# A change to a kernel

A Trainium2 kernel in raw Bass. Each change is traced through the code before it is run; then its result is given, and at the end why.

## The inputs

From the reference program:

~~~python
kernel_name = 'mk_recurrent_d1_jaxref_r4_dbd21a'
_drawn_inputs = setup_inputs
def setup_inputs(seed: int=0):
    np.random.seed(seed)
    _w = jnp.asarray
    def _L0_attn_setup():
        import jax, jax.numpy as jnp
        import numpy as np
        K_FACTOR = 0.5
        key = jax.random.key(seed)
        k1, k2, k3, k4 = jax.random.split(key, 4)
        B, S, H, I = (1, 512, 1024, 2752)
        x = jax.random.normal(k1, (B, S, H), dtype=jnp.float32)
        w_gate = jax.random.normal(k2, (I, H), dtype=jnp.float32) * 0.02
        w_up = jax.random.normal(k3, (I, H), dtype=jnp.float32) * 0.02
        w_down = jax.random.normal(k4, (H, I), dtype=jnp.float32) * 0.02
        return {'x': x, 'w_gate': w_gate, 'w_up': w_up, 'w_down': w_down}
    _L0_attn_in = _L0_attn_setup()
    def _L0_ffn_setup():
        import jax, jax.numpy as jnp
        import numpy as np
        D = 1024
        F = 2752
        B, S = (4, 512)
        key = jax.random.key(seed)
        k_x, k_g, k_u, k_d = jax.random.split(key, 4)
        scale = 0.02
        return {'x': jax.random.normal(k_x, (B, S, D), dtype=jnp.float32), 'W_gate': jax.random.normal(k_g, (F, D), dtype=jnp.float32) * scale, 'W_up': jax.random.normal(k_u, (F, D), dtype=jnp.float32) * scale, 'W_down': jax.random.normal(k_d, (D, F), dtype=jnp.float32) * scale}
    _L0_ffn_in = _L0_ffn_setup()
    _d = {'L0_attn_x': _L0_attn_in['x'], 'L0_attn_w_gate': _L0_attn_in['w_gate'], 'L0_attn_w_up': _L0_attn_in['w_up'], 'L0_attn_w_down': _L0_attn_in['w_down'], 'L0_ffn_W_gate': _L0_ffn_in['W_gate'], 'L0_ffn_W_up': _L0_ffn_in['W_up'], 'L0_ffn_W_down': _L0_ffn_in['W_down']}
    _x0 = _d['L0_attn_x']
    _d['L0_attn_x'] = jax.random.normal(jax.random.fold_in(jax.random.key(seed), 1), (4, 512, 1024), dtype=_x0.dtype)
    del _x0
    return _d
def setup_inputs(seed=0):
    import zlib
    import numpy as np
    out = dict(_drawn_inputs(seed))
    spreads = {}
    factors = {}
    for name, (base, spread) in spreads.items():
        noise = np.random.default_rng([zlib.crc32(name.encode()), seed]).standard_normal(out[name].shape)
        drawn = base * np.exp(spread * noise) if base else spread * noise
        out[name] = jnp.asarray(drawn.astype(out[name].dtype))
    for name, factor in factors.items():
        out[name] = (out[name] * factor).astype(out[name].dtype)
    return out
~~~

## The kernel

This version passes the check below. Parts that the changes do not touch are left out, as marked.

~~~python
from contextlib import ExitStack
import concourse.bass as bass
from concourse import mybir
F32 = mybir.dt.float32
F32R = mybir.dt.float32r
U32 = mybir.dt.uint32
I16 = mybir.dt.int16
BF16 = mybir.dt.bfloat16
ALU = mybir.AluOpType
ACT = mybir.ActivationFunctionType
P = 128
TOKENS = 2048
H = 1024
I = 2752
K_ZERO = int(0.5 * I)
EPS = 1e-5
TB = 512
# ... lines 18 to 32 stand in the diff
ROUNDS = 31
THREES = 5
BITS_B = NJ + THREES
BITS_D = ROUNDS - BITS_B
DVE_ROWS = 2
ACT_ROWS = NT - DVE_ROWS
# ... lines 39 to 48 stand in the diff
    names = iter(range(100))
    with ExitStack() as ctx:
        place = [base]
        def at(name, words_shape, dt, offset):
            return nc.alloc_sbuf_tensor_at(name, [P, *words_shape], dt, offset=offset)
        def take(nbytes):
            got = place[0]
            place[0] += -(-nbytes // 32) * 32
            assert place[0] <= nc.sbuf_usable_end, place[0]
            return got
        def sem(name):
            return ctx.enter_context(nc.semaphore(name))
        xn_at = take(2 * KC * TB * 4)
        xnT = at("xnT", [2, KC, TB], F32R, xn_at)
        hid_ring = at("hid_ring", [RING, 2, TB], F32R, xn_at)
        key_buf = at("key_buf", [NJ * TB], F32, take(NJ * TB * 4))
# ... lines 65 to 71 stand in the diff
        x_res = hid_buf[:, NT * H:2 * NT * H].rearrange("p (t h) -> p t h", t=NT)
        ring_at = take(RING * 2 * H * 4)
        w_hi = [at(f"w_hi{q}", [H], F32R, ring_at + q * 8 * H) for q in range(RING)]
        w_lo = [at(f"w_lo{q}", [H], F32R, ring_at + q * 8 * H + 4 * H) for q in range(RING)]
        w_raw = [at(f"w_raw{q}", [H], F32, ring_at + q * 8 * H + 4 * H) for q in range(RING)]
        ranks = at("ranks", [I], I16, take(2 * I))
        signs = at("signs", [I], BF16, take(2 * I))
        ident = at("ident", [P], F32, take(4 * P))
        def small(name, shape, dt=F32):
# ... lines 81 to 95 left out
        limits = small("limits", [NT])
# ... lines 97 to 100 left out
        ps = ctx.enter_context(nc.psum_tensor("ps", [P, 8, TB], F32))
        landed = [sem(f"landed{q}") for q in range(RING)]
# ... lines 103 to 109 stand in the diff
        xn_turned = sem("xn_turned")
        xn_hi = sem("xn_hi")
        xn_ready = sem("xn_ready")
        a_mm = sem("a_mm")
        a_silu = sem("a_silu")
        a_prod = sem("a_prod")
        a_free = sem("a_free")
        b_silu = sem("b_silu")
        b_free = sem("b_free")
        hid_hi = sem("hid_hi")
        hid_lo = sem("hid_lo")
# ... lines 121 to 124 left out
        ha_odd = sem("ha_odd")
        ad_mm = sem("ad_mm")
        ad_free = sem("ad_free")
        out_ready = sem("out_ready")
        stored = sem("stored")
        sel_init = sem("sel_init")
        sel_step = sem("sel_step")
        cand_ready = sem("cand_ready")
# ... lines 133 to 140 left out
        consts = sem("consts")
        hid_used = tiles_done
        block = ctx.enter_context(nc.Block())
# ... lines 144 to 177 stand in the diff
                pe.wait_ge(lo_ready, n + 1)
            def down(b, m, j, q, hid_n, mm, order=range(NT), bank_free=None):
                weights(b * TILES + m)
                pe.wait_ge(hid_lo, hid_n + 1)
                s = q[1]
                q = q[0]
                last = j == NJ - 1
                for t in order:
                    for semaphore, value in bank_free(t) if bank_free else ():
# ... lines 187 to 192 stand in the diff
                    for half in range(2):
                        pe.matmul(ps[:, 2 * t + half, :], hi, w_lo[q][:, half * TB:(half + 1) * TB],
# ... lines 195 to 203 stand in the diff
                pe.wait_ge(xn_normed, b * NT + NT)
                for k in range(KC):
                    pe.wait_ge(ad_free, b * NT + (k // 2 + 1))
# ... lines 207 to 251 stand in the diff
                with pe.Fori(1, LOOP4) as i:
                    for r in range(RING):
                        down(b, i * RING + (BD0 + r), None, (r, r), b * (2 * NJ) + i * RING + r, bd_mm)
                for j in range(LOOP4 * RING, NJ):
                    down(b, BD0 + j, j, (j % RING, j % RING), b * (2 * NJ) + j, bd_mm)
                pe.wait_ge(masked, b * NT + NT)
# ... lines 258 to 267 stand in the diff
                    return [(ha_even, b * (NJ // 2) + turns), (ha_odd, b * (NJ // 2) + turns)]
                down(b, AD0, 0, (2, 0), b * (2 * NJ) + NJ, ad_mm, order=(3, 0, 1, 2), bank_free=after_turn)
                for j in range(1, RING):
                    down(b, AD0 + j, j, ((j + 2) % RING, j % RING), b * (2 * NJ) + (NJ + j), ad_mm)
                with pe.Fori(1, LOOP4) as i:
                    for r in range(RING):
                        down(b, i * RING + (AD0 + r), None, ((r + 2) % RING, r), b * (2 * NJ) + i * RING + (NJ + r), ad_mm)
                for j in range(LOOP4 * RING, NJ):
# ... lines 276 to 286 stand in the diff
                    if t > DVE_ROWS:
                        act.wait_ge(act_counted, n * ACT_ROWS + (t - DVE_ROWS))
                    act.activation(signs[:, :], keys[:, t, :], ACT.Sign, bias=cand_f[:, t:t + 1], scale=-1.0,
                                   accum_out=counts[:, t:t + 1]).then_inc(act_counted, 1)
# ... lines 291 to 340 stand in the diff
                        hid_split((r + 3) % RING, hid_b[:, bass.ds(i * RING + (r + 3), 1), :].rearrange("p o n -> p (o n)"))
# ... lines 342 to 351 stand in the diff
                            act.wait_ge(found_ready, b + 1)
                        act.wait_ge(signs_used, b * NT + (t + 1))
                        act.activation(signs[:, :], keys[:, t, :], ACT.Sign, bias=found_f[:, t:t + 1], scale=-1.0,
                                       accum_out=sign_sum[:, t:t + 1]).then_inc(signed, 1)
                for t in range(NT):
                    if t < NT - 1:
                        act.wait_ge(bd_mm, b * (NT - 1) + (t + 1))
                    else:
                        act.wait_ge(tiles_done, b * TILES + (AD0 + RING))
# ... lines 361 to 367 stand in the diff
                        hid_split(c, hid_a[:, c, :])
                act.wait_ge(ha_even, b * (NJ // 2) + NJ // 2)
# ... lines 370 to 420 stand in the diff
            dve.sem_inc(signs_used, 1)
            dve.wait_ge(consts, 2)
            NORM_STEPS = 4 + 9
            def norm(n):
                done = [0]
                def step(ins):
# ... lines 427 to 434 stand in the diff
                dve.memset(var[:, :], EPS)
                for t in range(NT):
                    ins = dve.bn_aggr(mean_var[:, t, :], stats[:, t, :, :])
                step(ins)
                step(dve.tensor_tensor(var[:, :], mean_var[:, :, 1], var[:, :], ALU.add))
                step(dve.tensor_scalar(rstd[:, :].bitcast(U32), var[:, :].bitcast(U32), -0.5, float(0x5F3759DF), ALU.mult, ALU.add))
                for _ in range(3):
                    step(dve.scalar_tensor_tensor(out=newton[:, :], in0=rstd[:, :], scalar=-0.5, in1=var[:, :], op0=ALU.mult, op1=ALU.mult))
# ... lines 443 to 445 left out
                for t in range(NT):
                    dve.tensor_scalar(prods[:, t, 0:H], prods[:, t, 0:H], mean_var[:, t, 0:1], rstd[:, t:t + 1],
                                      ALU.subtract, ALU.mult).then_inc(xn_normed, 1)
            ROUND_STEPS = DVE_ROWS + 3
            def search_round(n):
                for t in range(DVE_ROWS):
                    if t > 0:
                        dve.wait_ge(sel_step, n * ROUND_STEPS + t)
                    dve.tensor_scalar(ranks[:, :], keys[:, t, :], cand_f[:, t:t + 1], 0.0, ALU.is_lt, ALU.add,
                                      accum_out=counts[:, t:t + 1]).then_inc(sel_step, 1)
                base = n * ROUND_STEPS
                dve.wait_ge(sel_step, base + DVE_ROWS)
                dve.wait_ge(act_counted, n * ACT_ROWS + ACT_ROWS)
                dve.tensor_tensor(accept[:, :], counts[:, :], limits[:, :], ALU.is_le).then_inc(sel_step, 1)
                dve.wait_ge(sel_step, base + (DVE_ROWS + 1))
                dve.tensor_scalar(bit[:, :], bit[:, :], 1, None, ALU.logical_shift_right).then_inc(sel_step, 1)
# ... lines 462 to 498 stand in the diff
                with dve.Fori(0, SEARCH4) as i:
                    for r in range(RING):
                        hid_lo_part((r + 3) % RING, hid_b[:, bass.ds(i * RING + (r + 3), 1), :].rearrange("p o n -> p (o n)"),
                                    b * (2 * NJ) + i * RING + (r + 3))
                        if r % 2 == 0:
                            dve.wait_ge(cand_ready, b * (ROUNDS + 1) + i * 2 + (BITS_B + r // 2 + 1))
                            search_round(b * ROUNDS + i * 2 + (BITS_B + r // 2))
                CHECK_STEPS = ACT_ROWS + 2
                def check_found():
                    dve.tensor_tensor(cand[:, :], found[:, :], ones[:, :], ALU.add).then_inc(chk_step, 1)
                    dve.wait_ge(chk_step, b * CHECK_STEPS + 1)
                    for t in range(DVE_ROWS, NT):
                        dve.tensor_scalar(ranks[:, :], keys[:, t, :], cand_f[:, t:t + 1], 0.0, ALU.is_lt, ALU.add,
                                          accum_out=counts[:, t:t + 1]).then_inc(chk_step, 1)
                        dve.wait_ge(chk_step, b * CHECK_STEPS + (t - DVE_ROWS + 2))
                    dve.tensor_scalar(accept[:, DVE_ROWS:NT], counts[:, DVE_ROWS:NT], K_ZERO - 0.5, None, ALU.is_le).then_inc(chk_step, 1)
                    dve.wait_ge(chk_step, b * CHECK_STEPS + CHECK_STEPS)
                    dve.memset(bit[:, :], 0)
                    dve.copy_predicated(found[:, DVE_ROWS:NT], accept[:, DVE_ROWS:NT], cand[:, DVE_ROWS:NT]).then_inc(found_ready, 1)
                def mask(t):
# ... lines 519 to 526 left out
                    dve.scalar_tensor_tensor(out=need2[:, :], in0=ranks[:, I - 1:I], scalar=0.5, in1=sign_sum[:, t:t + 1],
                                             op0=ALU.mult, op1=ALU.subtract).then_inc(tie_step, 1)
                    dve.wait_ge(tie_step, base + 3)
                    if 2 * K_ZERO != I:
                        raise NotImplementedError("another share of zeros")
# ... lines 532 to 535 left out
                    dve.sem_inc(signs_used, 1)
# ... lines 537 to 543 stand in the diff
                        check_found()
                    elif j % 2 == 1 and (j - SEARCH4 * RING - 1) // 2 < NT:
                        mask((j - SEARCH4 * RING - 1) // 2)
                dve.wait_ge(masked, b * NT + NT)
                for j in range(0, NJ, 2):
                    dve.wait_ge(turned, b * NJ + (j + 1))
                    dve.tensor_copy(hid_a[:, j, :], ps[:, j % 8, :]).then_inc(ha_even, 1)
                    c = (j - EARLY - 1) // 4
                    if j > EARLY and (j - EARLY - 1) % 4 == 0 and c < AHEAD:
                        hid_lo_part(c, hid_a[:, c, :], b * (2 * NJ) + (NJ + c))
                with dve.Fori(0, LOOP4) as i:
                    for r in range(RING):
# ... lines 556 to 562 stand in the diff
                        dve.wait_ge(ad_mm, b * (NT - 1) + (t + 1))
                    else:
                        dve.wait_ge(tiles_done, b * TILES + (TILES + RING))
                    dve.wait_ge(g_ready, b * NT + (t + 1))
                    dve.tensor_tensor(silu_g[:, t, :], ps[:, 2 * t:2 * t + 2, :], silu_g[:, t, :], ALU.mult).then_inc(ad_free, 1)
def kernel(L0_attn_x, L0_attn_w_gate, L0_attn_w_up, L0_attn_w_down, L0_ffn_W_gate, L0_ffn_W_up, L0_ffn_W_down):
# ... lines 569 to 586 stand in the diff
    build(nc, *args, out)
    r = run_bass_kernel_spmd(nc, [arrays], core_ids=[0])
    return r.results[0]["out"].reshape(L0_attn_x.shape)
~~~

## The check

Each version is built for the chip and then run in the instruction-level simulator with its race detector on. The run must end, and the outputs must be finite and agree with the reference within bounds. A version can fail by a data race, a semaphore race, a deadlock, NaN or inf, wrong values, a read of memory that it has not written, or a refusal by the build. The simulator fills memory that was never written with NaN and refuses most reads of bytes that still belong to an earlier tile.

## Change 1, to the kernel above

~~~diff
--- before.py
+++ after.py
@@ -18,15 +18,18 @@
 NB = TOKENS // TB
 NT = TB // P
 KC = H // P
-SLAB = 344
+SLAB = 512
 NS = I // SLAB
+REST = I - NS * SLAB
+SLABS = NS + 1
 NJ = -(-I // P)
-IP = NJ * P
+TAIL = I - (NJ - 1) * P
 RING = 4
 AHEAD = RING - 1
-A_TILES = NS * KC
+A_TILES = NS * KC + KC // 2
 B_TILES = 2 * NJ
 TILES = A_TILES + B_TILES + 2 * NJ
+REST0 = NS * KC
 B0 = A_TILES
 BD0 = B0 + B_TILES
 AD0 = BD0 + NJ
@@ -39,10 +42,14 @@
 LOOP4 = NJ // 4 - 1
 EARLY = 9
 SEARCH4 = BITS_D // 2
-assert NS * SLAB == I and A_TILES % RING == 0 and B0 % RING == 0 and BD0 % RING == 0
-assert AD0 % RING == 2 and TILES % RING == 0 and NJ == 4 * LOOP4 + 6 and 2 * SEARCH4 == BITS_D and 4 * SEARCH4 + 1 + 2 * NT < NJ
+assert 4 * REST * 4 <= 4 * H and REST0 % RING == 0 and 2 * TAIL == P and NJ % 2 == 0 and B0 % RING == 0 and BD0 % RING == 0
+assert KC // 2 == RING and AD0 % RING == 2 and TILES % RING == 0 and NJ == 4 * LOOP4 + 6 and 2 * SEARCH4 == BITS_D and 4 * SEARCH4 + 1 + 2 * NT < NJ
 assert I % 2 == 0 and TOKENS % TB == 0
-def build(nc, x, w_a, w_b, wd_b, wd_a, out):
+def width(m):
+    if REST0 <= m < B0:
+        return 4 * REST
+    return H // 2 if BD0 - 2 <= m < BD0 else H
+def build(nc, x, w_a, w_rest, w_b, w_tail, wd_b, wd_a, out):
     x_v = x.rearrange("(b t p) h -> b p t h", t=NT, p=P)
     out_v = out.rearrange("(b t p) h -> b p t h", t=NT, p=P)
     base = -(-nc.sbuf_base // 64) * 64
@@ -65,7 +72,7 @@
         keys = key_buf[:, 0:NT * I].rearrange("p (t i) -> p t i", t=NT)
         key_bits = keys.bitcast(U32)
         hid_a = key_buf[:, :].rearrange("p (j n) -> p j n", j=NJ)
-        prods = at("prods", [NT, IP], F32, take(NT * IP * 4))
+        prods = at("prods", [NT, I], F32, take(NT * I * 4))
         hid_buf = at("hid_buf", [NJ * TB], F32, take(NJ * TB * 4))
         hid_b = hid_buf[:, :].rearrange("p (j n) -> p j n", j=NJ)
         silu_g = hid_buf[:, 0:NT * H].rearrange("p (t h) -> p t h", t=NT)
@@ -103,7 +110,7 @@
         tiles_done = sem("tiles_done")
         hi_ready = sem("hi_ready")
         lo_ready = sem("lo_ready")
-        x_landed = sem("x_landed")
+        x_landed = [sem(f"x_landed{t}") for t in range(NT)]
         xres_landed = sem("xres_landed")
         ln_step = sem("ln_step")
         xn_normed = sem("xn_normed")
@@ -144,34 +151,41 @@
         @block.sync
         def _(sp):
             sp.sem_inc(tiles_done, RING)
-            sp.dma_start(prods[:, :, 0:H], x_v[0]).then_inc(x_landed, 16)
-            def load(q, first, n, src):
-                if not first:
-                    sp.wait_ge(tiles_done, n + 1)
-                width = src.shape[-1]
-                sp.dma_start(w_raw[q][:, 0:width], src).then_inc(landed[q], 16)
+            for t in range(NT):
+                sp.dma_start(prods[:, t, 0:H], x_v[0][:, t, :]).then_inc(x_landed[t], 16)
+            def load(n, m, src):
+                q = m % RING
+                sp.wait_ge(tiles_done, n + 1)
+                sp.dma_start(w_raw[q][:, 0:width(m)], src).then_inc(landed[q], 16)
+            def tile(src, at):
+                return src[bass.ds(at, 1)].rearrange("o p n -> (o p) n")
             with sp.Fori(0, NB) as b:
-                with sp.Fori(0, A_TILES // RING) as i:
+                with sp.Fori(0, REST0 // RING) as i:
                     for q in range(RING):
-                        load(q, False, b * TILES + i * RING + q, w_a[bass.ds(i * RING + q, 1)].rearrange("o p n -> (o p) n"))
-                with sp.Fori(0, B_TILES // RING) as i:
+                        load(b * TILES + i * RING + q, q, tile(w_a, i * RING + q))
+                for m in range(REST0, B0):
+                    load(b * TILES + m, m, w_rest[m - REST0])
+                with sp.Fori(0, B_TILES // RING - 1) as i:
                     for q in range(RING):
-                        load(q, False, b * TILES + (B0 + q) + i * RING, w_b[bass.ds(i * RING + q, 1)].rearrange("o p n -> (o p) n"))
+                        load(b * TILES + (B0 + q) + i * RING, B0 + q, tile(w_b, i * RING + q))
+                for m in range(BD0 - RING, BD0):
+                    load(b * TILES + m, m, w_b[m - B0] if m < BD0 - 2 else w_tail[m - (BD0 - 2)])
                 with sp.Fori(0, NJ // RING) as i:
                     for q in range(RING):
-                        load(q, False, b * TILES + (BD0 + q) + i * RING, wd_b[bass.ds(i * RING + q, 1)].rearrange("o p n -> (o p) n"))
+                        load(b * TILES + (BD0 + q) + i * RING, BD0 + q, tile(wd_b, i * RING + q))
                 for j in range(NJ // RING * RING, NJ):
-                    load(j % RING, False, b * TILES + (BD0 + j), wd_b[j])
+                    load(b * TILES + (BD0 + j), BD0 + j, wd_b[j])
                 for j in range(6):
-                    load((AD0 + j) % RING, False, b * TILES + (AD0 + j), wd_a[j])
+                    load(b * TILES + (AD0 + j), AD0 + j, wd_a[j])
                 sp.wait_ge(tiles_done, b * TILES + (AD0 + 2 + RING))
                 sp.dma_start(x_res, x_v[bass.ds(b, 1)].rearrange("o p t h -> (o p) t h")).then_inc(xres_landed, 16)
-                sp.dma_start(prods[:, :, 0:H], x_v[bass.ds((b + 1) % NB, 1)].rearrange("o p t h -> (o p) t h")).then_inc(x_landed, 16)
+                for t in range(NT):
+                    sp.dma_start(prods[:, t, 0:H], x_v[bass.ds((b + 1) % NB, 1), :, t, :].rearrange("o p h -> (o p) h")).then_inc(x_landed[t], 16)
                 with sp.Fori(0, (NJ - 6) // RING) as i:
                     for q in range(RING):
-                        load(q, False, b * TILES + (AD0 + 6 + q) + i * RING, wd_a[bass.ds(i * RING + (6 + q), 1)].rearrange("o p n -> (o p) n"))
+                        load(b * TILES + (AD0 + 6 + q) + i * RING, AD0 + 6 + q, tile(wd_a, i * RING + (6 + q)))
             for q in range(AHEAD):
-                load(q, False, NB * TILES + q, w_a[q])
+                load(NB * TILES + q, q, w_a[q])
         @block.tensor
         def _(pe):
             def weights(n):
@@ -187,6 +201,14 @@
                         pe.wait_ge(semaphore, value)
                     hi = hid_ring[:, s, 0, t * P:(t + 1) * P]
                     lo = hid_ring[:, s, 1, t * P:(t + 1) * P]
+                    if last:
+                        for part, stop in ((w_hi[q], False), (w_lo[q], True)):
+                            for half in range(2):
+                                ins = pe.matmul(ps[:, 2 * t + half, :], hi, part[:, half * TB:(half + 1) * TB],
+                                                start=False, stop=stop)
+                        if t < NT - 1:
+                            ins.then_inc(mm, 1)
+                        continue
                     for half in range(2):
                         pe.matmul(ps[:, 2 * t + half, :], hi, w_hi[q][:, half * TB:(half + 1) * TB],
                                   start=(j == 0), stop=False)
@@ -195,9 +217,7 @@
                                   start=False, stop=False)
                     for half in range(2):
                         ins = pe.matmul(ps[:, 2 * t + half, :], lo, w_hi[q][:, half * TB:(half + 1) * TB],
-                                        start=False, stop=last)
-                    if last and t < NT - 1:
-                        ins.then_inc(mm, 1)
+                                        start=False, stop=False)
                 ins.then_inc(tiles_done, 1)
             pe.wait_ge(ident_ready, 2)
             with pe.Fori(0, NB) as b:
@@ -207,45 +227,65 @@
                     for t in range(NT):
                         ins = pe.transpose(ps[:, k, t * P:(t + 1) * P], prods[:, t, k * P:(k + 1) * P], ident[:, :])
                     ins.then_inc(xn_turned, 1)
+                def a_products(k, q, gate, up, n, first_of_slab):
+                    wide = gate.stop - gate.start
+                    first, last = k == 0, k == KC - 1
+                    for t in range(NT):
+                        if first:
+                            pe.wait_ge(a_free, first_of_slab + (t + 1))
+                            pe.wait_ge(xn_ready, b * KC + (2 * t + 2))
+                        hi = xnT[:, 0, k, t * P:(t + 1) * P]
+                        lo = xnT[:, 1, k, t * P:(t + 1) * P]
+                        pe.matmul(ps[:, 2 * t, 0:wide], hi, w_hi[q][:, gate], start=first, stop=False)
+                        pe.matmul(ps[:, 2 * t, 0:wide], hi, w_lo[q][:, gate], start=False, stop=False)
+                        pe.matmul(ps[:, 2 * t + 1, 0:wide], hi, w_hi[q][:, up], start=first, stop=False)
+                        pe.matmul(ps[:, 2 * t + 1, 0:wide], hi, w_lo[q][:, up], start=False, stop=False)
+                        pe.matmul(ps[:, 2 * t, 0:wide], lo, w_hi[q][:, gate], start=False, stop=last)
+                        ins = pe.matmul(ps[:, 2 * t + 1, 0:wide], lo, w_hi[q][:, up], start=False, stop=last)
+                        if last and t < NT - 1:
+                            ins.then_inc(a_mm, 1)
+                    return ins
                 with pe.Fori(0, NS) as s:
                     for k in range(KC):
-                        q = k % RING
-                        weights(b * TILES + s * KC + k)
-                        for t in range(NT):
-                            if k == 0:
-                                pe.wait_ge(a_free, b * (NS * NT) + s * NT + (t + 1))
-                                pe.wait_ge(xn_ready, b * KC + (2 * t + 2))
-                            hi = xnT[:, 0, k, t * P:(t + 1) * P]
-                            lo = xnT[:, 1, k, t * P:(t + 1) * P]
-                            gate, up = slice(0, SLAB), slice(SLAB, 2 * SLAB)
-                            first, last = k == 0, k == KC - 1
-                            pe.matmul(ps[:, 2 * t, 0:SLAB], hi, w_hi[q][:, gate], start=first, stop=False)
-                            pe.matmul(ps[:, 2 * t, 0:SLAB], hi, w_lo[q][:, gate], start=False, stop=False)
-                            pe.matmul(ps[:, 2 * t + 1, 0:SLAB], hi, w_hi[q][:, up], start=first, stop=False)
-                            pe.matmul(ps[:, 2 * t + 1, 0:SLAB], hi, w_lo[q][:, up], start=False, stop=False)
-                            pe.matmul(ps[:, 2 * t, 0:SLAB], lo, w_hi[q][:, gate], start=False, stop=last)
-                            ins = pe.matmul(ps[:, 2 * t + 1, 0:SLAB], lo, w_hi[q][:, up], start=False, stop=last)
-                            if last and t < NT - 1:
-                                ins.then_inc(a_mm, 1)
+                        n = b * TILES + s * KC + k
+                        weights(n)
+                        a_products(k, k % RING, slice(0, SLAB), slice(SLAB, 2 * SLAB), n,
+                                   b * (SLABS * NT) + s * NT).then_inc(tiles_done, 1)
+                for k in range(KC):
+                    n = b * TILES + (REST0 + k // 2)
+                    if k % 2 == 0:
+                        weights(n)
+                    at_col = k % 2 * 2 * REST
+                    ins = a_products(k, k // 2 % RING, slice(at_col, at_col + REST), slice(at_col + REST, at_col + 2 * REST), n,
+                                     b * (SLABS * NT) + NS * NT)
+                    if k % 2 == 1:
                         ins.then_inc(tiles_done, 1)
-                with pe.Fori(0, NJ // 2) as i:
+                def b_tile(q, bank, chunks, first, last):
+                    for n, k in enumerate(chunks):
+                        hi = w_hi[q][:, n * P:(n + 1) * P]
+                        lo = w_lo[q][:, n * P:(n + 1) * P]
+                        pe.matmul(ps[:, bank, :], hi, xnT[:, 0, k, :], start=(first and n == 0), stop=False)
+                        pe.matmul(ps[:, bank, :], hi, xnT[:, 1, k, :], start=False, stop=False)
+                        ins = pe.matmul(ps[:, bank, :], lo, xnT[:, 0, k, :], start=False, stop=(last and k == KC - 1))
+                    ins.then_inc(tiles_done, 1)
+                def b_chunk(i, c):
+                    pe.wait_ge(b_free, b * NJ + i * 2 + (c + 1))
+                    pe.wait_ge(a_free, b * (SLABS * NT) + (SLABS * NT + c + 1))
+                    for u in range(2):
+                        weights(b * TILES + i * RING + (B0 + 2 * c + u))
+                        if not isinstance(i, int) or c == 0:
+                            b_tile(2 * c + u, 2 * c + u, range(KC), True, True)
+                        else:
+                            b_tile(2 * c + u, 2 * c, range(u * KC // 2, (u + 1) * KC // 2), u == 0, u == 1)
+                with pe.Fori(0, NJ // 2 - 1) as i:
                     for c in range(2):
-                        pe.wait_ge(b_free, b * NJ + i * 2 + (c + 1))
-                        pe.wait_ge(a_free, b * (NS * NT) + (NS * NT + c + 1))
-                        for u in range(2):
-                            q = 2 * c + u
-                            weights(b * TILES + i * RING + (B0 + q))
-                            for k in range(KC):
-                                hi = w_hi[q][:, k * P:(k + 1) * P]
-                                lo = w_lo[q][:, k * P:(k + 1) * P]
-                                pe.matmul(ps[:, q, :], hi, xnT[:, 0, k, :], start=(k == 0), stop=False)
-                                pe.matmul(ps[:, q, :], hi, xnT[:, 1, k, :], start=False, stop=False)
-                                ins = pe.matmul(ps[:, q, :], lo, xnT[:, 0, k, :], start=False, stop=(k == KC - 1))
-                            ins.then_inc(tiles_done, 1)
+                        b_chunk(i, c)
+                for c in range(2):
+                    b_chunk(NJ // 2 - 1, c)
                 def after_b(t):
                     if t < 2:
                         return [(b_free, b * NJ + (NJ + t + 1))]
-                    return [(a_free, b * (NS * NT) + (NS * NT + t + 1))]
+                    return [(a_free, b * (SLABS * NT) + (SLABS * NT + t + 1))]
                 down(b, BD0, 0, (0, 0), b * (2 * NJ), bd_mm, order=(2, 3, 0, 1), bank_free=after_b)
                 for j in range(1, RING):
                     down(b, BD0 + j, j, (j % RING, j % RING), b * (2 * NJ) + j, bd_mm)
@@ -258,10 +298,13 @@
                 for j in range(NJ):
                     if j < 8:
                         pe.wait_ge(g_ready, b * NT + (j // 2 + 1))
-                    else:
+                    elif j < NJ - 1:
                         pe.wait_ge((ha_even, ha_odd)[j % 2], b * (NJ // 2) + (j - 8) // 2 + 1)
+                    if j == NJ - 2:
+                        pe.wait_ge(ha_odd, b * (NJ // 2) + (j - 7) // 2 + 1)
+                    rows = P if j < NJ - 1 else TAIL
                     for t in range(NT):
-                        ins = pe.transpose(ps[:, j % 8, t * P:(t + 1) * P], prods[:, t, j * P:(j + 1) * P], ident[:, :])
+                        ins = pe.transpose(ps[0:rows, j % 8, t * P:(t + 1) * P], prods[:, t, j * P:j * P + rows], ident[:, :])
                     ins.then_inc(turned, 1)
                 def after_turn(t):
                     turns = (NJ - 1 - 2 * t) // 8 * 4 + t + 1
@@ -276,11 +319,12 @@
                     down(b, AD0 + j, j, ((j + 2) % RING, j % RING), b * (2 * NJ) + (NJ + j), ad_mm)
         @block.scalar
         def _(act):
-            def hi(q, turn, width):
+            def hi(turn, m):
+                q, w = m % RING, width(m % TILES)
                 act.wait_ge(landed[q], turn * 16 + 16)
-                act.activation(w_hi[q][:, 0:width], w_raw[q][:, 0:width], ACT.Copy).then_inc(hi_ready, 1)
-            def hid_split(dst, src):
-                act.activation(hid_ring[:, dst, 0, :], src, ACT.Copy).then_inc(hid_hi, 1)
+                act.activation(w_hi[q][:, 0:w], w_raw[q][:, 0:w], ACT.Copy).then_inc(hi_ready, 1)
+            def hid_split(dst, src, rows=P):
+                act.activation(hid_ring[0:rows, dst, 0, :], src[0:rows], ACT.Copy).then_inc(hid_hi, 1)
             def count(n, extra):
                 act.wait_ge(cand_ready, n + extra + 1)
                 for t in range(DVE_ROWS, NT):
@@ -291,50 +335,64 @@
             act.wait_ge(consts, 1)
             act.activation(need2[:, :], need2[:, :], ACT.Silu)
             for q in range(AHEAD):
-                hi(q, 0, 2 * SLAB)
+                hi(0, q)
             with act.Fori(0, NB) as b:
                 turn = b * (TILES // RING)
                 for k in range(KC):
                     act.wait_ge(xn_turned, b * KC + (k + 1))
                     act.activation(xnT[:, 0, k, :], ps[:, k, :], ACT.Copy).then_inc(xn_hi, 1)
-                def silu_a(s, t):
+                def silu_a(s, t, wide, last_tile):
                     if t < NT - 1:
-                        act.wait_ge(a_mm, b * (NS * (NT - 1)) + s * (NT - 1) + (t + 1))
+                        act.wait_ge(a_mm, b * (SLABS * (NT - 1)) + s * (NT - 1) + (t + 1))
                     else:
-                        act.wait_ge(tiles_done, b * TILES + s * KC + (KC + RING))
-                    act.activation(keys[:, t, bass.ds(s * SLAB, SLAB)], ps[:, 2 * t, 0:SLAB], ACT.Silu).then_inc(a_silu, 1)
+                        act.wait_ge(tiles_done, last_tile + 1 + RING)
+                    act.activation(keys[:, t, bass.ds(s * SLAB, wide)], ps[:, 2 * t, 0:wide], ACT.Silu).then_inc(a_silu, 1)
                 with act.Fori(0, NS - 1) as s:
                     for k in range(AHEAD, KC + AHEAD):
                         if k == KC + AHEAD - 1:
                             for t in range(NT):
-                                silu_a(s, t)
-                        hi(k % RING, turn + s * (KC // RING) + k // RING, 2 * SLAB)
-                for k in range(AHEAD, KC + AHEAD):
-                    if k == KC + AHEAD - 1:
+                                silu_a(s, t, SLAB, b * TILES + s * KC + (KC - 1))
+                        hi(turn + s * (KC // RING) + k // RING, k)
+                for m in range(REST0 - KC + AHEAD, B0 + AHEAD):
+                    if m == REST0 + AHEAD - 1:
                         for t in range(NT):
-                            silu_a(NS - 1, t)
-                    hi(k % RING, turn + ((NS - 1) * KC + k) // RING, 2 * SLAB if k < KC else H)
-                act.wait_ge(stored, b * 16 + 16)
-                for first, end, rounds in ((0, THREES, 3), (THREES, NJ // 2, 2)):
+                            silu_a(NS - 1, t, SLAB, b * TILES + (REST0 - 1))
+                    if m == B0 + AHEAD - 1:
+                        for t in range(NT):
+                            silu_a(NS, t, REST, b * TILES + (B0 - 1))
+                    hi(turn + m // RING, m)
+                act.wait_ge(stored, b * (16 * NT) + 16)
+                def b_silu_chunk(i, c, rows, tiles):
+                    act.wait_ge(tiles_done, b * TILES + i * RING + (B0 + tiles + RING))
+                    dst = hid_b[0:rows, bass.ds(i * 2 + c, 1), :].rearrange("p o n -> p (o n)")
+                    act.activation(dst, ps[0:rows, 2 * c, :], ACT.Silu).then_inc(b_silu, 1)
+                for first, end, rounds in ((0, THREES, 3), (THREES, NJ // 2 - 1, 2)):
                     with act.Fori(first, end) as i:
                         n = b * ROUNDS + i * rounds + first * (3 - rounds)
                         for c in range(2):
                             m = B0 + 2 * c
-                            hi((m + 3) % RING, turn + i + (m + 3) // RING, H)
-                            act.wait_ge(tiles_done, b * TILES + i * RING + (m + 1 + RING))
-                            act.activation(hid_b[:, bass.ds(i * 2 + c, 1), :].rearrange("p o n -> p (o n)"), ps[:, 2 * c, :],
-                                           ACT.Silu).then_inc(b_silu, 1)
+                            hi(turn + i + (m + 3) // RING, m + 3)
+                            b_silu_chunk(i, c, P, 2 * c + 1)
                             count(n + c, b)
-                            hi((m + 4) % RING, turn + i + (m + 4) // RING, H)
+                            hi(turn + i + (m + 4) // RING, m + 4)
                         if rounds == 3:
                             count(n + 2, b)
+                i = NJ // 2 - 1
+                for c in range(2):
+                    m = BD0 - RING + 2 * c
+                    hi(turn + (m + 3) // RING, m + 3)
+                    if c == 0:
+                        b_silu_chunk(i, c, P, 1)
+                    count(b * ROUNDS + (i * 2 + THREES + c), b)
+                    hi(turn + (m + 4) // RING, m + 4)
+                b_silu_chunk(i, 1, TAIL, RING)
                 act.wait_ge(hid_used, b * TILES + (BD0 + RING))
                 for j in range(AHEAD):
                     act.wait_ge(b_free, b * NJ + (j + 3))
                     hid_split(j, hid_b[:, j, :])
                 with act.Fori(0, SEARCH4) as i:
                     for r in range(RING):
-                        hi((r + 3) % RING, turn + i + (BD0 + r + 3) // RING, H)
+                        hi(turn + i + (BD0 + r + 3) // RING, BD0 + r + 3)
                         act.wait_ge(hid_used, b * TILES + i * RING + (BD0 + r + RING))
                         if r == 0:
                             act.wait_ge(b_free, b * NJ + (NJ + 2))
@@ -342,10 +400,10 @@
                         if r % 2 == 0:
                             count(b * ROUNDS + i * 2 + (BITS_B + r // 2), b)
                 for j in range(SEARCH4 * RING, NJ):
-                    hi((j + 3) % RING, turn + (BD0 + j + 3) // RING, H)
+                    hi(turn + (BD0 + j + 3) // RING, BD0 + j + 3)
                     if j + AHEAD < NJ:
                         act.wait_ge(hid_used, b * TILES + (BD0 + j + RING))
-                        hid_split((j + 3) % RING, hid_b[:, j + AHEAD, :])
+                        hid_split((j + 3) % RING, hid_b[:, j + AHEAD, :], P if j + AHEAD < NJ - 1 else TAIL)
                     t = (j - SEARCH4 * RING - 1) // 2
                     if j % 2 == 1 and t < NT:
                         if t == 0:
@@ -361,7 +419,8 @@
                     act.activation(silu_g[:, t, :], ps[:, 2 * t:2 * t + 2, :], ACT.Silu).then_inc(g_ready, 1)
                 for j in range(1, NJ, 2):
                     act.wait_ge(turned, b * NJ + (j + 1))
-                    act.activation(hid_a[:, j, :], ps[:, j % 8, :], ACT.Copy).then_inc(ha_odd, 1)
+                    rows = P if j < NJ - 1 else TAIL
+                    act.activation(hid_a[0:rows, j, :], ps[0:rows, j % 8, :], ACT.Copy).then_inc(ha_odd, 1)
                     c = (j - EARLY) // 4
                     if j >= EARLY and (j - EARLY) % 4 == 0 and c < AHEAD:
                         act.wait_ge((ha_even, ha_odd)[c % 2], b * (NJ // 2) + (c // 2 + 1))
@@ -370,51 +429,52 @@
                 act.wait_ge(ha_odd, b * (NJ // 2) + NJ // 2)
                 with act.Fori(0, LOOP4) as i:
                     for r in range(RING):
-                        hi((AD0 + r + 3) % RING, turn + i + (AD0 + r + 3) // RING, H)
+                        hi(turn + i + (AD0 + r + 3) // RING, AD0 + r + 3)
                         act.wait_ge(hid_used, b * TILES + i * RING + (AD0 + r + RING))
                         hid_split((r + 3) % RING, hid_a[:, bass.ds(i * RING + (r + 3), 1), :].rearrange("p o n -> p (o n)"))
                 for j in range(LOOP4 * RING, NJ):
-                    hi((AD0 + j + 3) % RING, turn + (AD0 + j + 3) // RING, H if j + AHEAD < NJ else 2 * SLAB)
+                    hi(turn + (AD0 + j + 3) // RING, AD0 + j + 3)
                     if j + AHEAD < NJ:
                         act.wait_ge(hid_used, b * TILES + (AD0 + j + RING))
-                        hid_split((j + 3) % RING, hid_a[:, j + AHEAD, :])
+                        hid_split((j + 3) % RING, hid_a[:, j + AHEAD, :], P if j + AHEAD < NJ - 1 else TAIL)
         @block.gpsimd
         def _(pool):
             pool.memset(ident[:, :], 0.0).then_inc(ident_ready, 1)
             pool.wait_ge(ident_ready, 1)
             pool.affine_select(out=ident[:, :], in_=ident[:, :], compare_op=ALU.not_equal, fill=1.0, base=0,
                                pattern=[[-1, P]], channel_multiplier=1).then_inc(ident_ready, 1)
-            def lo(q, n, width):
+            def lo(n, m):
+                q, w = m % RING, width(m % TILES)
                 pool.wait_ge(hi_ready, n + 1)
-                pool.tensor_tensor(w_lo[q][:, 0:width], w_raw[q][:, 0:width], w_hi[q][:, 0:width].bitcast(F32),
+                pool.tensor_tensor(w_lo[q][:, 0:w], w_raw[q][:, 0:w], w_hi[q][:, 0:w].bitcast(F32),
                                    ALU.subtract).then_inc(lo_ready, 1)
             pool.dma_start(x_res[:, 0, 0:8], x_v[0][:, 0, 0:8]).then_inc(stored, 16)
             for q in range(AHEAD):
-                lo(q, q, 2 * SLAB)
+                lo(q, q)
             with pool.Fori(0, NB) as b:
-                lo(AHEAD, b * TILES + AHEAD, 2 * SLAB)
-                with pool.Fori(1, A_TILES // RING) as i:
-                    for q in range(RING):
-                        lo(q, b * TILES + i * RING + q, 2 * SLAB)
-                with pool.Fori(B0 // RING, TILES // RING) as i:
-                    for q in range(RING):
-                        lo(q, b * TILES + i * RING + q, H)
+                lo(b * TILES + AHEAD, AHEAD)
+                for first, end in ((RING, REST0), (B0, BD0 - RING), (BD0, TILES)):
+                    with pool.Fori(first // RING, end // RING) as i:
+                        for q in range(RING):
+                            lo(b * TILES + i * RING + q, first + q)
+                    if end < TILES:
+                        for m in range(end, end + RING):
+                            lo(b * TILES + m, m)
                 for q in range(AHEAD):
-                    lo(q, b * TILES + (TILES + q), 2 * SLAB)
+                    lo(b * TILES + (TILES + q), q)
                 pool.wait_ge(xres_landed, b * 16 + 16)
                 for t in range(NT):
                     pool.wait_ge(ad_free, b * NT + (NT + t + 1))
                     pool.tensor_tensor(x_res[:, t, :], x_res[:, t, :], silu_g[:, t, :], ALU.add).then_inc(out_ready, 1)
-                pool.wait_ge(out_ready, b * NT + NT)
-                pool.dma_start(out_v[bass.ds(b, 1)].rearrange("o p t h -> (o p) t h"), x_res).then_inc(stored, 16)
-            pool.wait_ge(stored, 16 * NB + 16)
+                    pool.wait_ge(out_ready, b * NT + (t + 1))
+                    pool.dma_start(out_v[bass.ds(b, 1), :, t, :].rearrange("o p h -> (o p) h"), x_res[:, t, :]).then_inc(stored, 16)
+            pool.wait_ge(stored, 16 * NT * NB + 16)
         @block.vector
         def _(dve):
             dve.memset(need2[:, :], 0.0).then_inc(consts, 1)
             dve.memset(ones[:, :], 1)
             dve.memset(limits[:, 0:DVE_ROWS], K_ZERO - 0.5)
-            dve.memset(limits[:, DVE_ROWS:NT], 2 * K_ZERO - I - 0.5)
-            dve.memset(prods[:, :, I:IP], 0.0).then_inc(consts, 1)
+            dve.memset(limits[:, DVE_ROWS:NT], 2 * K_ZERO - I - 0.5).then_inc(consts, 1)
             dve.sem_inc(a_free, NT)
             dve.sem_inc(b_free, 2)
             dve.sem_inc(ad_free, NT)
@@ -427,8 +487,8 @@
                     done[0] += 1
                     ins.then_inc(ln_step, 1)
                     dve.wait_ge(ln_step, n * NORM_STEPS + done[0])
-                dve.wait_ge(x_landed, n * 16 + 16)
-                for t in range(NT):
+                for t in range(NT):
+                    dve.wait_ge(x_landed[t], n * 16 + 16)
                     for h in range(2):
                         ins = dve.bn_stats(stats[:, t, h, :], prods[:, t, h * TB:(h + 1) * TB])
                 step(ins)
@@ -462,37 +522,50 @@
                 dve.copy_predicated(found[:, :], accept[:, :], cand[:, :]).then_inc(sel_step, 1)
                 dve.wait_ge(sel_step, base + ROUND_STEPS)
                 dve.tensor_tensor(cand[:, :], found[:, :], bit[:, :], ALU.bitwise_or).then_inc(cand_ready, 1)
-            def hid_lo_part(s, src, n):
+            def hid_lo_part(s, src, n, last=False):
                 dve.wait_ge(hid_hi, n + 1)
-                dve.tensor_tensor(hid_ring[:, s, 1, :], src, hid_ring[:, s, 0, :].bitcast(F32), ALU.subtract).then_inc(hid_lo, 1)
+                if last:
+                    dve.tensor_tensor(hid_ring[TAIL:P, s, 0, :], src[0:TAIL], hid_ring[0:TAIL, s, 0, :].bitcast(F32),
+                                      ALU.subtract).then_inc(hid_lo, 1)
+                else:
+                    dve.tensor_tensor(hid_ring[:, s, 1, :], src, hid_ring[:, s, 0, :].bitcast(F32), ALU.subtract).then_inc(hid_lo, 1)
             norm(0)
             with dve.Fori(0, NB) as b:
                 for k in range(KC):
                     dve.wait_ge(xn_hi, b * KC + (k + 1))
                     dve.tensor_tensor(xnT[:, 1, k, :], ps[:, k, :], xnT[:, 0, k, :].bitcast(F32), ALU.subtract).then_inc(xn_ready, 1)
+                def prod_keys(s, t, wide):
+                    dve.wait_ge(a_silu, b * (SLABS * NT) + s * NT + (t + 1))
+                    cols = bass.ds(s * SLAB, wide)
+                    dve.tensor_tensor(prods[:, t, cols], ps[:, 2 * t + 1, 0:wide], keys[:, t, cols], ALU.mult).then_inc(a_free, 1)
+                    dve.tensor_scalar(key_bits[:, t, cols], key_bits[:, t, cols], 0x7FFFFFFF, None, ALU.bitwise_and).then_inc(a_prod, 1)
                 with dve.Fori(0, NS) as s:
                     for t in range(NT):
-                        n = b * (NS * NT) + s * NT + t
-                        dve.wait_ge(a_silu, n + 1)
-                        cols = bass.ds(s * SLAB, SLAB)
-                        dve.tensor_tensor(prods[:, t, cols], ps[:, 2 * t + 1, 0:SLAB], keys[:, t, cols], ALU.mult).then_inc(a_free, 1)
-                        dve.tensor_scalar(key_bits[:, t, cols], key_bits[:, t, cols], 0x7FFFFFFF, None, ALU.bitwise_and).then_inc(a_prod, 1)
+                        prod_keys(s, t, SLAB)
+                for t in range(NT):
+                    prod_keys(NS, t, REST)
                 dve.memset(found[:, :], 0).then_inc(sel_init, 1)
                 dve.memset(bit[:, :], 1 << (ROUNDS - 1)).then_inc(sel_init, 1)
                 dve.wait_ge(sel_init, b * 2 + 2)
-                dve.wait_ge(a_prod, b * (NS * NT) + NS * NT)
+                dve.wait_ge(a_prod, b * (SLABS * NT) + SLABS * NT)
                 dve.tensor_copy(cand[:, :], bit[:, :]).then_inc(cand_ready, 1)
-                for first, end, rounds in ((0, THREES, 3), (THREES, NJ // 2, 2)):
-                  with dve.Fori(first, end) as i:
-                    n = i * rounds + first * (3 - rounds)
-                    for c in range(2):
-                        for r in range(c, c + 1 if c == 0 else rounds):
-                            dve.wait_ge(cand_ready, b * (ROUNDS + 1) + n + (r + 1))
-                            search_round(b * ROUNDS + n + r)
-                        dve.wait_ge(b_silu, b * NJ + i * 2 + (c + 1))
-                        dve.wait_ge(tiles_done, b * TILES + i * RING + (B0 + 2 * c + 2 + RING))
-                        chunk = hid_b[:, bass.ds(i * 2 + c, 1), :].rearrange("p o n -> p (o n)")
+                def rounds_and_chunk(i, c, rounds, n):
+                    for r in range(c, c + 1 if c == 0 else rounds):
+                        dve.wait_ge(cand_ready, b * (ROUNDS + 1) + n + (r + 1))
+                        search_round(b * ROUNDS + n + r)
+                    dve.wait_ge(b_silu, b * NJ + i * 2 + (c + 1))
+                    dve.wait_ge(tiles_done, b * TILES + i * RING + (B0 + 2 * c + 2 + RING))
+                    chunk = hid_b[:, bass.ds(i * 2 + c, 1), :].rearrange("p o n -> p (o n)")
+                    if not isinstance(i, int) or c == 0:
                         dve.tensor_tensor(chunk, ps[:, 2 * c + 1, :], chunk, ALU.mult).then_inc(b_free, 1)
+                    else:
+                        dve.tensor_tensor(chunk[0:TAIL], ps[TAIL:P, 2 * c, :], chunk[0:TAIL], ALU.mult).then_inc(b_free, 1)
+                for first, end, rounds in ((0, THREES, 3), (THREES, NJ // 2 - 1, 2)):
+                    with dve.Fori(first, end) as i:
+                        for c in range(2):
+                            rounds_and_chunk(i, c, rounds, i * rounds + first * (3 - rounds))
+                for c in range(2):
+                    rounds_and_chunk(NJ // 2 - 1, c, 2, NJ - 2 + THREES)
                 dve.wait_ge(b_free, b * NJ + (NJ + 2))
                 for j in range(AHEAD):
                     hid_lo_part(j, hid_b[:, j, :], b * (2 * NJ) + j)
@@ -537,7 +610,7 @@
                     dve.tensor_tensor(prods[:, t, 0:I], prods[:, t, 0:I], ranks[:, :], ALU.mult).then_inc(masked, 1)
                 for j in range(SEARCH4 * RING, NJ):
                     if j + AHEAD < NJ:
-                        hid_lo_part((j + 3) % RING, hid_b[:, j + AHEAD, :], b * (2 * NJ) + (j + AHEAD))
+                        hid_lo_part((j + 3) % RING, hid_b[:, j + AHEAD, :], b * (2 * NJ) + (j + AHEAD), j + AHEAD == NJ - 1)
                     if j == SEARCH4 * RING:
                         dve.wait_ge(cand_ready, b * (ROUNDS + 1) + (ROUNDS + 1))
                         dve.memset(accept[:, :], 0)
@@ -556,7 +629,7 @@
                         hid_lo_part((r + 3) % RING, hid_a[:, bass.ds(i * RING + (r + 3), 1), :].rearrange("p o n -> p (o n)"),
                                     b * (2 * NJ) + i * RING + (NJ + r + 3))
                 for j in range(LOOP4 * RING, NJ - AHEAD):
-                    hid_lo_part((j + 3) % RING, hid_a[:, j + AHEAD, :], b * (2 * NJ) + (NJ + j + AHEAD))
+                    hid_lo_part((j + 3) % RING, hid_a[:, j + AHEAD, :], b * (2 * NJ) + (NJ + j + AHEAD), j + AHEAD == NJ - 1)
                 norm(b + 1)
                 for t in range(NT):
                     if t < NT - 1:
@@ -569,18 +642,22 @@
     import numpy as np
     import concourse.bacc as bacc
     from concourse.bass_utils import run_bass_kernel_spmd
-    def padded(w, rows):
-        full = np.zeros((rows, w.shape[1]), w.dtype)
-        full[:w.shape[0]] = w
-        return full
     x = np.ascontiguousarray(np.asarray(L0_attn_x).reshape(TOKENS, H))
-    parts = [np.asarray(w).reshape(NS, SLAB, KC, P).transpose(0, 2, 3, 1) for w in (L0_attn_w_gate, L0_attn_w_up)]
-    w_a = np.ascontiguousarray(np.concatenate(parts, axis=3)).reshape(A_TILES, P, 2 * SLAB)
-    parts = [padded(np.asarray(w), IP).reshape(NJ, P, KC, P).transpose(0, 3, 2, 1) for w in (L0_ffn_W_gate, L0_ffn_W_up)]
-    w_b = np.ascontiguousarray(np.stack(parts, axis=1)).reshape(B_TILES, P, H)
-    wd_b = padded(np.ascontiguousarray(np.asarray(L0_ffn_W_down).T), IP).reshape(NJ, P, H)
-    wd_a = padded(np.ascontiguousarray(np.asarray(L0_attn_w_down).T), IP).reshape(NJ, P, H)
-    arrays = {"x": x, "w_a": w_a, "w_b": w_b, "wd_b": wd_b, "wd_a": wd_a}
+    gate_up = [np.asarray(w) for w in (L0_attn_w_gate, L0_attn_w_up)]
+    whole = [w[:NS * SLAB].reshape(NS, SLAB, KC, P).transpose(0, 2, 3, 1) for w in gate_up]
+    w_a = np.ascontiguousarray(np.concatenate(whole, axis=3)).reshape(REST0, P, 2 * SLAB)
+    rest = [w[NS * SLAB:].reshape(REST, KC // 2, 2, P).transpose(1, 3, 2, 0) for w in gate_up]
+    w_rest = np.ascontiguousarray(np.stack(rest, axis=3)).reshape(KC // 2, P, 4 * REST)
+    gate_up = [np.asarray(w) for w in (L0_ffn_W_gate, L0_ffn_W_up)]
+    whole = [w[:(NJ - 1) * P].reshape(NJ - 1, P, KC, P).transpose(0, 3, 2, 1) for w in gate_up]
+    w_b = np.ascontiguousarray(np.stack(whole, axis=1)).reshape(B_TILES - 2, P, H)
+    tail = [w[(NJ - 1) * P:].reshape(TAIL, 2, KC // 2, P).transpose(1, 3, 2, 0) for w in gate_up]
+    w_tail = np.ascontiguousarray(np.stack(tail, axis=3)).reshape(2, P, H // 2)
+    def down(w):
+        by_feature = np.asarray(w).T
+        return np.ascontiguousarray(np.concatenate([by_feature, by_feature[-TAIL:]])).reshape(NJ, P, H)
+    arrays = {"x": x, "w_a": w_a, "w_rest": w_rest, "w_b": w_b, "w_tail": w_tail,
+              "wd_b": down(L0_ffn_W_down), "wd_a": down(L0_attn_w_down)}
     nc = bacc.Bacc("TRN2", target_bir_lowering=False, num_devices=1)
     args = [nc.dram_tensor(name, a.shape, mybir.dt.from_np(a.dtype), kind="ExternalInput").ap() for name, a in arrays.items()]
     out = nc.dram_tensor("out", (TOKENS, H), F32, kind="ExternalOutput").ap()
~~~

### Trace

1. The hunks, in order.
- Constants: `SLAB` 512, `NS` 5, `REST` 192, `SLABS` 6, `TAIL` 64, `REST0` 40, `B0` 44, `BD0` 88, `AD0` 110, `TILES` 132.
- Asserts and `width(m)`: 768 for tiles 40..43, 512 for tiles 86 and 87, else 1024.
- `prods` loses its padding.
- `x_landed` becomes four semaphores.
- SP: per-`t` loads of `x`; weight loads sized by `width(m)`; new sources `w_rest`, `w_tail`.
- PE `down`: a packed last chunk.
- PE: `a_products`, rest slab, `b_tile`, `b_chunk`, tail chunk in bank 2.
- PE transposes: 64 rows at `j` = 21; `ha_odd` wait moved.
- ACT: `hi(turn, m)`, `silu_a`, `stored` wait, `b_silu_chunk`, peeled last pair, `rows` in `hid_split` and `hid_a`.
- Pool: `lo(n, m)`, three ranges, four stores.
- DVE: padding memset removed, `prod_keys`, `rounds_and_chunk`, `hid_lo_part(last)`.
- Host layouts.

2. Asserts and space. 4·192·4 = 3072 ≤ 4096; 40, 44, 88 and 132 divide by 4; 110 % 4 = 2; 22 = 4·4 + 6; `SEARCH4` = 2 and 17 < 22. All hold. `prods` shrinks by 1 KiB per partition.

3. SP widths. The loops cover tiles 0..39 (`width(q)` = 1024), 40..43 with the true `m` (768), 44..83 (1024), 84..87 with the true `m` (1024, 1024, 512, 512), then 88 onward. Each destination matches its source. Tile 86 therefore writes only `w_raw[2][:, 0:512]`.

4. Pool widths. The ranges are 4..39, 40..43, 44..83, 84..87, 88..131, plus tile 3 and the three tiles ahead. Every tile is visited once, in order, with its true width, so `lo_ready` still counts tiles.

5. Rest slab. Can PE and ACT block each other? `a_products` at `k` = 0 waits `a_free` ≥ 20 + t + 1; with the initial 4 that is slab 4's product for `t`. ACT runs `silu_a(4, ...)` at `m` = 42, waiting `tiles_done` ≥ 44, tile 39 done. The preceding `hi` of tile 41 needs only tile 37. `silu_a(5, ...)` at `m` = 46 waits for 48, tile 43 done, and `hi` of 43 lies earlier. `tiles_done` rises at odd `k`, four times. `w_rest` is laid out (tile, partition, k parity, gate/up, 192), which `at_col = k % 2 * 2 * REST` matches. No cycle, and columns 2560..2751 of `keys` and `prods` get written.

6. ACT widths before and after the B loop. The first loop covers tiles 3..34 at 1024, and `range(35, 47)` passes true indices. The peeled pair passes 87, 88, 89, 90, widths 512, 1024, 1024, 1024, all as loaded.

7. ACT widths inside the B loop. Does every tile converted there have width 1024? The calls are `hi(turn + i + (m + 3) // RING, m + 3)` and the same with `m + 4`, where `m = B0 + 2 * c` carries no `i`. The static indices are 47, 48, 49, 50, each of width 1024. The real tile is 4i more. Trip 0 converts 47..50, trip 5 converts 67..70, and the last trip, `i` = 9, converts 83, 84, 85, 86. Tile 86 is the first tail tile. ACT executes `act.activation(w_hi[q][:, 0:w], w_raw[q][:, 0:w], ACT.Copy)` with q = 2 and w = 1024, while step 3 gave a load of 512 columns.

8. Who wrote columns 512..1023 of slot 2? `w_raw2` and `w_lo2` are two tensors at the same offset, `ring_at + q * 8 * H + 4 * H`. Tile 82's load wrote those bytes as `w_raw2`, and Pool's `tensor_tensor(w_lo[q][:, 0:w], ...)` for tile 82 then overwrote all 1024 columns as `w_lo2`. Tile 86's load retakes only the first 512. ACT thus reads, under the name `w_raw2`, bytes whose last writer was `w_lo2` for tile 82. The old code passed an exact width to every `hi` call, so this read is new. It is ordered: `lo_ready` to PE, `tiles_done` ≥ 87 to SP, `landed[2]` to ACT. The bytes are finite, and `b_tile` reads only columns 0..511 for this tile. The outputs are unharmed, but this is a read of bytes that still hold an earlier tile's data, on every schedule, in block 0.

9. Tail chunk on PE. `b_chunk(10, 1)` waits `b_free` ≥ 22, chunk 19 multiplied, which frees banks 2 and 3. Tiles 86 and 87 accumulate into bank 2 with `start` only at u = 0, n = 0. `w_tail` holds gate 64 then up 64 per `k`, so partitions 0..63 take gate and 64..127 take up. ACT's `b_silu_chunk(10, 1, TAIL, RING)` waits 44 + 40 + 8 = 92, tile 87 done. DVE waits `b_silu` ≥ 22 before it reads `ps[TAIL:P, 2, :]`, so the two readers of bank 2 are in sequence. Only one input of that product lies in SBUF, so the start-partition comparison in the Trainium skill's "VectorE: DVE Perf Modes" has no pair to reject.

10. Search rounds. The loop's second range uses 2i + 5; the peeled pair uses 25 and 26 on ACT, and `NJ - 2 + THREES` = 25 with r = 0, 1 on DVE. Count 26 needs `cand_ready` from round 25, which DVE gives before it waits on `b_silu`. ACT's `hi` of tile 90 needs tile 86, which needs `b_free` ≥ 22. The chain moves forward.

11. Packed last `down`. ACT writes `hid_ring[0:64, s, 0]` after `hid_used`; DVE waits `hid_hi` and writes partitions 64..127 from two SBUF inputs that both start at partition 0. Chunk 21 falls in the static tails on all three engines (loops end at chunk 10 and 18 on ACT and DVE, 15 on PE), so partitions 64..127 of `hid_b` and `hid_a` chunk 21 are never read. The host repeats the last 64 rows, so both halves meet the same weights. At t = 3 the last matmul carries `tiles_done`.

12. Transposes. `j` = 20 waits `ha_even` ≥ 7 and `ha_odd` ≥ 7; the second is what `j` = 21 needed for bank 5, copy of chunk 13. Columns 2688..2751 lie inside `prods`. The removed memset's `consts` increment moved to the `limits` memset, so the count still reaches 2.

13. DMA semaphores. ACT waits `stored` ≥ 64b + 16, the total of every DMA on `stored` issued before block b, so no partial count meets it; block b's stores come after ACT passes. Each store follows `out_ready` ≥ 4b + t + 1. Each `x_landed[t]` has one DMA per block and a wait of 16n + 16.

14. Weighing. Counts, layouts and waits close everywhere except step 7. The over-wide `hi` of tile 86 is certain and comes in block 0, before the tail code runs. If the simulator tracks ownership across the aliased `w_raw2` and `w_lo2`, it should refuse that read; if it does not, the stale values go unused and the run could pass. A build refusal of the partition-shifted DVE operands is a smaller risk. The forecast is a refused read of stale bytes in slot 2.

Verdict before the run: it reads memory that it has not written, or goes out of bounds (chance of passing: 24 in 100).

### Result

The version read memory that it had not written, or went out of bounds.

~~~text
RuntimeError: Attempt to read data for sbuf tensor w_raw2_64 (id: 21) accessed memory that's potentially conflicting with
  - w_lo2_60 (line 60, 
~~~

## Trying a fix

Steps 7 and 8 found this: `w_raw2_64` (id 21) is slot 2's `w_raw2`; `w_lo2_60` is its alias `w_lo2`, last written for tile 82. The message is cut after line 60. ACT needs tile 86's true index, 512 columns wide; peeling pair 9 supplies it.

~~~diff
--- before.py
+++ after.py
@@ -367,5 +367,5 @@
                     dst = hid_b[0:rows, bass.ds(i * 2 + c, 1), :].rearrange("p o n -> p (o n)")
                     act.activation(dst, ps[0:rows, 2 * c, :], ACT.Silu).then_inc(b_silu, 1)
-                for first, end, rounds in ((0, THREES, 3), (THREES, NJ // 2 - 1, 2)):
+                for first, end, rounds in ((0, THREES, 3), (THREES, NJ // 2 - 2, 2)):
                     with act.Fori(first, end) as i:
                         n = b * ROUNDS + i * rounds + first * (3 - rounds)
@@ -378,12 +378,12 @@
                         if rounds == 3:
                             count(n + 2, b)
-                i = NJ // 2 - 1
-                for c in range(2):
-                    m = BD0 - RING + 2 * c
-                    hi(turn + (m + 3) // RING, m + 3)
-                    if c == 0:
-                        b_silu_chunk(i, c, P, 1)
-                    count(b * ROUNDS + (i * 2 + THREES + c), b)
-                    hi(turn + (m + 4) // RING, m + 4)
+                for i in (NJ // 2 - 2, NJ // 2 - 1):
+                    for c in range(2):
+                        m = B0 + i * RING + 2 * c
+                        hi(turn + (m + 3) // RING, m + 3)
+                        if i < NJ // 2 - 1 or c == 0:
+                            b_silu_chunk(i, c, P, 2 * c + 1)
+                        count(b * ROUNDS + (i * 2 + THREES + c), b)
+                        hi(turn + (m + 4) // RING, m + 4)
                 b_silu_chunk(i, 1, TAIL, RING)
                 act.wait_ge(hid_used, b * TILES + (BD0 + RING))
~~~

The ACT loop now ends at tile 82. Pair 9 converts 83 to 86 and pair 10 converts 87 to 90, so 86 and 87 take 512 columns, as loaded. Turns, chunk waits and counts 23 to 26 keep their values and order, and no space is added. The risk is a fault hidden behind the first: the packed tail's partition-shifted operands, its shared bank 2, or a race around the four stores. The other widths close, which favours a pass. Chance of passing: 78 in 100.

The patched version passed the check.

The pass confirms that the width of tile 86's copy was the fault and that the peeled pair's turns, chunk waits and counts hold together in the simulator; the patched version was not run on a chip. The patch cures the fault: ACT copies the 512 columns that were loaded. It adds no wait and gives up no part of the change; one trip of the hardware loop is unrolled.

## Why change 1 failed

The deciding rule is the simulator's, seen in the message: it refuses most reads, under the old name, of bytes that another tensor has taken over by a write, until they are written under it again. Before the change every B tile was loaded 1024 wide, which retook the whole slot before the copy.

By the code only the checker objects: the read is ordered through `tiles_done` and `landed[2]`, and `b_tile` uses columns 0..511 of that tile (not run on a chip).

The trace in hindsight. Steps 7 and 8 decided it, and both hold.

Step 14 left open whether the simulator tracks ownership across `w_raw2` and `w_lo2`; the message settles that it does. The doubt in step 14 about a build refusal of the partition-shifted DVE operands of steps 9 and 11 is settled too: the failing version built and reached the simulator, and the patched version passed with those operands unchanged. Step 8's claim that the stale columns leave the outputs unharmed was not run.

To carry over. When a change makes some tiles narrower and a hardware loop takes its width from a static index, compute the real tile numbers of the last trip, look-ahead included, on each engine and compare each width with the loaded one. Where the buffer is aliased under two names, check which name last wrote the columns beyond the load.
